# Ordering of the Pool engine's constant fills at the start of the attention block

A Trainium2 kernel in raw Bass, reviewed for correctness before it was run.

## The reference

~~~python
import numpy as np
import jax
import jax.numpy as jnp
def _softmax(x, axis=-1):
    return jax.nn.softmax(x, axis=axis)
def _gelu(x):
    return jax.nn.gelu(x, approximate=True)
def _silu(x):
    return jax.nn.silu(x)
def _sigmoid(x):
    return jax.nn.sigmoid(x)
def _layernorm(x, axis=-1, eps=1e-05):
    m = jnp.mean(x, axis=axis, keepdims=True)
    v = jnp.var(x, axis=axis, keepdims=True)
    return (x - m) / jnp.sqrt(v + eps)
def _scatter_add(tgt, idx, src, axis=0):
    return tgt.at[idx].add(src)
def _segment_sum(src, seg, n):
    return jax.ops.segment_sum(src, seg, n)
kernel_name = 'mk_prb_d1_jaxref_r4_c99b77'
def setup_inputs(seed: int=0):
    np.random.seed(seed)
    _w = jnp.asarray
    def _L0_attn_setup():
        import jax, jax.numpy as jnp
        import numpy as np
        HIDDEN = 256
        HEADS = 16
        HEAD_DIM = HIDDEN // HEADS
        SCALE = HEAD_DIM ** (-0.5)
        key = jax.random.key(seed)
        ks = jax.random.split(key, 9)
        init = 1.0 / np.sqrt(HIDDEN)
        hidden_states = jax.random.normal(ks[0], (8, 256, HIDDEN), dtype=jnp.float32)
        def lin(k):
            kw, kb = jax.random.split(k)
            W = jax.random.uniform(kw, (HIDDEN, HIDDEN), jnp.float32, -init, init)
            b = jax.random.uniform(kb, (HIDDEN,), jnp.float32, -init, init)
            return (W, b)
        Wq, bq = lin(ks[1])
        Wk, bk = lin(ks[2])
        Wv, bv = lin(ks[3])
        Wo, bo = lin(ks[4])
        return {'hidden_states': hidden_states, 'Wq': Wq, 'bq': bq, 'Wk': Wk, 'bk': bk, 'Wv': Wv, 'bv': bv, 'Wo': Wo, 'bo': bo}
    _L0_attn_in = _L0_attn_setup()
    def _L0_ffn_setup():
        import jax, jax.numpy as jnp
        import numpy as np
        N_EXPERTS = 16
        TOPK = 2
        CAPACITY_FACTOR = 1.0
        EPS_GATE = 1e-06
        LN_EPS = 1e-05
        key = jax.random.key(seed)
        ks = jax.random.split(key, 8)
        B, S, D, F, E = (4, 512, 256, 1024, N_EXPERTS)
        Fp = F // E
        s = 0.02
        return {'x': jax.random.normal(ks[0], (B, S, D), dtype=jnp.float32), 'wg': s * jax.random.normal(ks[1], (D, E), dtype=jnp.float32), 'bg': jnp.zeros((E,), dtype=jnp.float32), 'w1': s * jax.random.normal(ks[2], (E, D, Fp), dtype=jnp.float32), 'b1': jnp.zeros((E, Fp), dtype=jnp.float32), 'w2': s * jax.random.normal(ks[3], (E, Fp, D), dtype=jnp.float32), 'b2': jnp.zeros((E, D), dtype=jnp.float32), 'gamma': jnp.ones((D,), dtype=jnp.float32), 'beta': jnp.zeros((D,), dtype=jnp.float32)}
    _L0_ffn_in = _L0_ffn_setup()
    _d = {'L0_attn_hidden_states': _L0_attn_in['hidden_states'], 'L0_attn_Wq': _L0_attn_in['Wq'], 'L0_attn_bq': _L0_attn_in['bq'], 'L0_attn_Wk': _L0_attn_in['Wk'], 'L0_attn_bk': _L0_attn_in['bk'], 'L0_attn_Wv': _L0_attn_in['Wv'], 'L0_attn_bv': _L0_attn_in['bv'], 'L0_attn_Wo': _L0_attn_in['Wo'], 'L0_attn_bo': _L0_attn_in['bo'], 'L0_ffn_wg': _L0_ffn_in['wg'], 'L0_ffn_bg': _L0_ffn_in['bg'], 'L0_ffn_w1': _L0_ffn_in['w1'], 'L0_ffn_b1': _L0_ffn_in['b1'], 'L0_ffn_w2': _L0_ffn_in['w2'], 'L0_ffn_b2': _L0_ffn_in['b2'], 'L0_ffn_gamma': _L0_ffn_in['gamma'], 'L0_ffn_beta': _L0_ffn_in['beta']}
    _x0 = _d['L0_attn_hidden_states']
    _d['L0_attn_hidden_states'] = jax.random.normal(jax.random.fold_in(jax.random.key(seed), 1), (4, 2048, 256), dtype=_x0.dtype)
    del _x0
    return _d
def reference(L0_attn_hidden_states, L0_attn_Wq, L0_attn_bq, L0_attn_Wk, L0_attn_bk, L0_attn_Wv, L0_attn_bv, L0_attn_Wo, L0_attn_bo, L0_ffn_wg, L0_ffn_bg, L0_ffn_w1, L0_ffn_b1, L0_ffn_w2, L0_ffn_b2, L0_ffn_gamma, L0_ffn_beta):
    def _L0_attn_ref(hidden_states, Wq, bq, Wk, bk, Wv, bv, Wo, bo):
        import jax, jax.numpy as jnp
        import numpy as np
        HIDDEN = 256
        HEADS = 16
        HEAD_DIM = HIDDEN // HEADS
        SCALE = HEAD_DIM ** (-0.5)
        b, s, d = hidden_states.shape
        q = (hidden_states @ Wq.T + bq).reshape(b, s, HEADS, HEAD_DIM)
        k = (hidden_states @ Wk.T + bk).reshape(b, s, HEADS, HEAD_DIM)
        v = (hidden_states @ Wv.T + bv).reshape(b, s, HEADS, HEAD_DIM)
        q = q * SCALE
        scores = jnp.einsum('bqhd,bkhd->bhqk', q, k)
        probs = jax.nn.softmax(scores.astype(jnp.float32), axis=-1).astype(scores.dtype)
        out = jnp.einsum('bhqk,bkhd->bqhd', probs, v).reshape(b, s, d)
        return out @ Wo.T + bo
    def _L0_ffn_ref(x, wg, bg, w1, b1, w2, b2, gamma, beta):
        import jax, jax.numpy as jnp
        import numpy as np
        N_EXPERTS = 16
        TOPK = 2
        CAPACITY_FACTOR = 1.0
        EPS_GATE = 1e-06
        LN_EPS = 1e-05
        B, S, D = x.shape
        E = wg.shape[1]
        capacity = int(CAPACITY_FACTOR * B)
        scores = jax.nn.softmax(x @ wg + bg, axis=-1)
        _, top_i = jax.lax.top_k(scores, TOPK)
        mask = jax.nn.one_hot(top_i, E, dtype=scores.dtype).sum(-2)
        masked = scores * mask
        denom = masked.sum(0, keepdims=True) + EPS_GATE
        route = masked / denom * capacity
        route_e = jnp.transpose(route, (2, 0, 1))
        max_len = S // 2
        _, seq_ids = jax.lax.top_k(route_e, max_len)
        seq_ids = jnp.sort(seq_ids, axis=-1)
        b_idx = jnp.arange(B)[None, :, None]
        xg = x[b_idx, seq_ids]
        h = jnp.einsum('ebld,edf->eblf', xg, w1) + b1[:, None, None, :]
        h = jax.nn.gelu(h, approximate=False)
        out = jnp.einsum('eblf,efd->ebld', h, w2) + b2[:, None, None, :]
        outs = jnp.zeros_like(x).at[b_idx, seq_ids].add(out)
        z = x + outs
        mu = z.mean(-1, keepdims=True)
        var = ((z - mu) ** 2).mean(-1, keepdims=True)
        return (z - mu) / jnp.sqrt(var + LN_EPS) * gamma + beta
    x = L0_attn_hidden_states
    xn = _layernorm(x, axis=-1)
    x = x + _L0_attn_ref(xn, L0_attn_Wq, L0_attn_bq, L0_attn_Wk, L0_attn_bk, L0_attn_Wv, L0_attn_bv, L0_attn_Wo, L0_attn_bo) + _L0_ffn_ref(xn, L0_ffn_wg, L0_ffn_bg, L0_ffn_w1, L0_ffn_b1, L0_ffn_w2, L0_ffn_b2, L0_ffn_gamma, L0_ffn_beta)
    return x
_drawn_inputs = setup_inputs
def setup_inputs(seed=0):
    import zlib
    import numpy as np
    out = dict(_drawn_inputs(seed))
    spreads = {'L0_ffn_bg': (0.0, 0.757),
     'L0_ffn_b1': (0.0, 2.0),
     'L0_ffn_b2': (0.0, 0.321),
     'L0_ffn_gamma': (1.0, 0.6),
     'L0_ffn_beta': (0.0, 0.8)}
    factors = {'L0_attn_Wq': 8.0,
     'L0_attn_bq': 8.0,
     'L0_attn_Wk': 8.0,
     'L0_attn_bk': 64.0,
     'L0_attn_Wv': 8.0,
     'L0_attn_bv': 5.15,
     'L0_attn_Wo': 4.423,
     'L0_attn_bo': 17.111,
     'L0_ffn_wg': 4.862,
     'L0_ffn_w1': 7.169,
     'L0_ffn_w2': 3.164}
    for name, (base, spread) in spreads.items():
        noise = np.random.default_rng([zlib.crc32(name.encode()), seed]).standard_normal(out[name].shape)
        drawn = base * np.exp(spread * noise) if base else spread * noise
        out[name] = jnp.asarray(drawn.astype(out[name].dtype))
    for name, factor in factors.items():
        out[name] = (out[name] * factor).astype(out[name].dtype)
    return out
~~~

## The kernel before

This version failed with a data race:

~~~text
RaceCondition: Serialization hazard (Pool instruction with Q7 core 0 writing SBUF partitions 96-111 then Pool instruction with Q7 core 6 writing SBUF partitions 96-111): the earlier instruction is Pool instruction #327 and engine Pool is only synchronized with Pool instructions through #326 when the current instruction issues; two Q7 cores both reading, or both writing, the same 16 SBUF partitions at the same time can corrupt data and hang the Pool engine (seen on trn2 hardware). Make the Pool engine wait for the earlier instruction's completion before it issues the current one.
Earlier instruction:
I-3045 :  PL Memset out=[dt.float32@prob0_set+196608:[[2048, 32], [1, 2048]]] mode=Const constant=1065353216  update:S[a_ones_set]++1
Current instruction:
I-3046 :  PL Memset out=[dt.float32@v_head0_set:[[512, 128], [1, 512]]] mode=Const constant=1065353216  update:S[a_ones_set]++1
~~~

Parts that the change does not touch are left out, as marked.

~~~python
from contextlib import ExitStack
import concourse.bass as bass
from concourse import mybir
from concourse.alu_op_type import AluOpType as ALU
F32 = mybir.dt.float32
BF16 = mybir.dt.bfloat16
I32 = mybir.dt.int32
F32R = mybir.dt.float32r
RING = 4
ACT = mybir.ActivationFunctionType
AX = mybir.AxisListType
ds = bass.ds
P = 128
B, S, D = 4, 2048, 256
H = 16
HD = D // H
E, F = 16, 64
TOPK_TOKENS = S // 2
TOKENS = B * S
TILES = TOKENS // P
BLK = 512
TPB = BLK // P
NBLK = TOKENS // BLK
BPS = S // BLK
ST = S // P
KC = D // P
EP = E // 2
HEADS = B * H
EPS_LN, EPS_GATE = 1e-5, 1e-6
SCALE = float(HD) ** -0.5
PARTS = 3
FEAT = 3 * HD
LOWER, UPPER = 0, 64
SHIFT = 2
VW = 32
# ... lines 36 to 45 left out
def build(nc, x, wqT, wkT, wvT, woT, bq, bk, bv, bo, wg, bg, w1, b1, w2, b2, gamma, beta, out):
    top = ExitStack()
    with top:
        def sb(name, shape, dt=F32, ctx=top):
            return ctx.enter_context(nc.sbuf_tensor(name, shape, dt))
        def ps(name, shape, ctx):
            return ctx.enter_context(nc.psum_tensor(name, shape, F32))
        def sem(name):
            return top.enter_context(nc.semaphore(name))
        q_parts = nc.dram_tensor("q_parts", [2, B * D, S], F32).ap()
        k_parts = nc.dram_tensor("k_parts", [2, B * D, S], F32).ap()
        att_dram = nc.dram_tensor("att_dram", [HEADS, P, BLK], F32).ap()
        mask_b = nc.dram_tensor("mask_b", [B * E, S], BF16).ap()
        inverse_dram = nc.dram_tensor("inverse_dram", [HEADS * BPS, PARTS, BLK], BF16).ap()
# ... lines 60 to 277 left out
def project(nc, sem, sb, ps, t):
    M = 2 * KC
# ... lines 280 to 308 left out
    TOP = 30
# ... lines 310 to 317 left out
    with nc.Block() as block:
# ... lines 319 to 377 left out
        def _(dve):
# ... lines 379 to 424 left out
            STEP, UNROLL = 3, 3
            UPPER = TOP - 15
# ... lines 427 to 440 left out
def experts(nc, sem, sb, ps, t):
    QTR = EP // 4
# ... lines 443 to 462 left out
    AHEAD = 2
# ... lines 464 to 560 left out
                pe.wait_ge(loaded, (blk + 1) * 32)
                for k in range(TPB):
                    pe.matmul(o_ps[k], mask_rows[:, k * P:(k + 1) * P], t["b2_rows"][:, :],
                              start=False, stop=True).then_inc(summed, 1)
            for e in range(AHEAD):
                hide(0, 0, e)
            with pe.Fori(0, NBLK // 2 - 1) as i:
                for u in range(2):
                    block_step(i * 2 + u, u)
            for u in range(2):
                block_step(NBLK - 2 + u, u, following=(u == 0))
        @block.scalar
        def _(act):
            act.activation(t["warm"][:, :], t["ident"][:, 0:1], ACT.Gelu)
            act.sem_inc(gelu, 2)
            act.sem_inc(split, 2)
            def round_xn(blk, u):
                act.activation(xn_hi[u][:, :], xn(blk), ACT.Copy).then_inc(xn_rounded, 1)
            def hidden_units(blk, e):
                n = blk * EP + e
                act.wait_ge(hidden, n + 1)
                act.wait_ge(split, n + 1)
                act.activation(g[e % 2][:, :], h_ps[e % 2][:, :], ACT.Gelu, bias=t["b1_col"][:, e:e + 1]).then_inc(gelu, 1)
                act.wait_ge(gated, n + 1)
                act.wait_ge(used, n + 1)
                act.activation(g_hi[e % 2][:, :], g[e % 2][:, :], ACT.Copy).then_inc(rounded, 1)
            def block_step(blk, u, following=True):
                for e in range(EP):
                    hidden_units(blk, e)
                    if following and e == 1:
                        act.wait_ge(hidden, blk * EP)
                        round_xn(blk + 1, 1 - u)
            round_xn(0, 0)
            for k, piece in enumerate(pieces):
                act.wait_ge(piece_in[k], 16 * len(piece))
                for src, hi, lo in piece:
                    ins = act.activation(hi, src, ACT.Copy)
                ins.then_inc(piece_rounded, 1)
            act.wait_ge(piece_split, 5)
            block_step(0, 0)
            with act.Fori(0, NBLK // 2 - 1) as i:
                for u in range(2):
                    block_step(i * 2 + 1 + u, 1 - u)
            block_step(NBLK - 1, 1, following=False)
        @block.vector
        def _(dve):
            dve.sem_inc(z_done, TPB)
            def gate(blk, e):
                q = e // QTR
                if e % QTR == 0:
                    dve.wait_ge(masks_in[q % 2], (blk * 2 + q // 2 + 1) * 32)
                dve.wait_ge(gelu, blk * EP + e + 3)
                dve.tensor_tensor(g[e % 2][:, :], g[e % 2][:, :], mask_bc[q % 2][:, e % QTR, :], ALU.mult).then_inc(gated, 1)
            def renormalise(blk):
                dve.wait_ge(loaded, (blk + 1) * 32)
                for k in range(TPB):
                    st = stats[:, ds(blk * TPB + k, 1), :].rearrange("p n s -> p (n s)")
                    ins = dve.tensor_scalar(z[:, k, :], x_in[:, k, :], st[:, 0:1], st[:, 1:2], ALU.subtract, ALU.mult)
                ins.then_inc(renormed, 1)
                dve.wait_ge(renormed, blk + 1)
                dve.tensor_tensor(x_in[:, :, :], x_in[:, :, :], t["shift_bc"][:, :].unsqueeze(1).broadcast_to([P, TPB, D]),
                                  ALU.add).then_inc(shifted, 1)
            def add_sum(blk):
                for k in range(TPB):
                    dve.wait_ge(summed, blk * TPB + k + 1)
                    dve.tensor_tensor(z[:, k, :], z[:, k, :], o_ps[k], ALU.add).then_inc(z_done, 1)
            def statistics(blk):
                dve.wait_ge(z_done, blk * TPB + 2 * TPB)
                for k in range(TPB):
                    ins = dve.bn_stats(bn[:, k, :], z[:, k, :])
                ins.then_inc(bn_done, 1)
                wait_apart(dve, bn_done, blk + 1, t["passed"][0])
                for k in range(TPB):
                    ins = dve.bn_aggr(mv[:, k, :], bn[:, k, :])
                ins.then_inc(mv_done, 1)
            def scale(blk):
                dve.wait_ge(rstd_done, blk + 1)
                for k in range(TPB):
                    ins = dve.tensor_scalar(z[:, k, :], z[:, k, :], mv[:, k, 0:1], rstd[:, k:k + 1], ALU.subtract, ALU.mult)
                ins.then_inc(normed, 1)
            def times_gamma(blk):
                dve.wait_ge(normed, blk + 1)
                dve.tensor_tensor(z[:, :, :], z[:, :, :], t["gamma_bc"][:, :].unsqueeze(1).broadcast_to([P, TPB, D]),
                                  ALU.mult).then_inc(scaled, 1)
            def split_xn(blk, u):
                dve.wait_ge(xn_rounded, blk + 1)
                dve.tensor_tensor(xn_lo[u][:, :], xn(blk), xn_hi[u][:, :].bitcast(F32), ALU.subtract).then_inc(xn_split, 1)
            def gates(blk, u, last=True, following=True):
                for e in range(EP):
                    gate(blk, e)
                    if last and e == AHEAD - 1:
                        add_sum(blk - 1)
                        statistics(blk - 1)
                    if last and e == AHEAD:
                        scale(blk - 1)
                    if last and e == AHEAD + 1:
                        times_gamma(blk - 1)
                    if following and e == AHEAD + 2:
                        split_xn(blk + 1, 1 - u)
                    if e == EP - 1:
                        renormalise(blk)
            split_xn(0, 0)
            for k, piece in enumerate(pieces):
                dve.wait_ge(piece_rounded, k + 1)
                for src, hi, lo in piece:
                    ins = dve.tensor_tensor(lo, src, hi.bitcast(F32), ALU.subtract)
                ins.then_inc(piece_split, 1)
            dve.wait_ge(piece_split, 6)
            gates(0, 0, last=False)
            with dve.Fori(0, NBLK // 2 - 1) as i:
                for u in range(2):
                    gates(i * 2 + 1 + u, 1 - u)
            gates(NBLK - 1, 1, following=False)
            add_sum(NBLK - 1)
            statistics(NBLK - 1)
            scale(NBLK - 1)
            times_gamma(NBLK - 1)
        @block.gpsimd
        def _(pool):
            pool.sem_inc(based, 2)
            def split_units(blk, e):
                n = blk * EP + e
                pool.wait_ge(rounded, n + 1)
                pool.tensor_tensor(g_lo[e % 2][:, :], g[e % 2][:, :], g_hi[e % 2][:, :].bitcast(F32), ALU.subtract).then_inc(split, 1)
            def invert(blk):
                chain = Chain(pool, pool_chain, blk)
                wait_apart(pool, mv_done, blk + 1, t["passed"][2])
                chain(pool.tensor_scalar(var[:, :], mv[:, :, 1], EPS_LN, None, ALU.add))
                pool.tensor_tensor(rstd[:, :], var[:, :], t["minus_half"][:, :], ALU.pow).then_inc(rstd_done, 1)
            def finish(blk):
                pool.wait_ge(shifted, blk + 1)
                pool.wait_ge(scaled, blk + 1)
                pool.tensor_tensor(tok_all[:, ds(blk, 1), :].rearrange("p n (k d) -> p (n k) d", k=TPB),
                                   z[:, :, :], x_in[:, :, :], ALU.add).then_inc(based, 1)
            def block_step(blk, last=True):
                for e in range(EP):
                    split_units(blk, e)
                    if last and e == AHEAD - 1:
                        invert(blk - 1)
                    if last and e == AHEAD + 1:
                        finish(blk - 1)
            block_step(0, last=False)
            with pool.Fori(1, NBLK) as blk:
                block_step(blk)
            invert(NBLK - 1)
            finish(NBLK - 1)
def attend(nc, sem, sb, ps, t):
    R = 3
    U = 6
    QB = S // BLK
    PAIRS = ST * 2
    EARLY = 10
    TURN_AT, TURN_AFTER = 13, 1
    LAG = 2
    SLOTS = ST * QB + 1
    LOADS = 4
    ROUNDS = (HEADS - 4) // U
    q_feat = [sb(f"q_feat{r}", [P, S], F32R) for r in range(2)]
    k_feat = [sb(f"k_feat{r}", [P, S], F32R) for r in range(2)]
    prob = [sb(f"prob{r}", [P, S]) for r in range(R)]
    v_head = [sb(f"v_head{r}", [P, ST, VW]) for r in range(R)]
    att = [sb(f"att{r}", [P, BLK]) for r in range(2)]
    half_max = [sb(f"half_max{r}", [P, ST, 2]) for r in range(R)]
    row_max = [sb(f"row_max{r}", [P, ST]) for r in range(R)]
    shift = sb("shift", [P, SHIFT, ST], F32R)
    shift_t = sb("shift_t", [SHIFT * ST, P], F32R)
    s_ps = [ps(f"s_ps{r}", [P, BLK]) for r in range(R)]
    m_ps = [ps(f"m_ps{r}", [P, 2 * BLK]) for r in range(2)]
    a_ps = ps("a_ps", [P, BLK])
    LOW, UP = slice(LOWER, LOWER + FEAT), slice(UPPER, UPPER + FEAT + SHIFT)
    SHIFT_ROWS = slice(UPPER + FEAT, UPPER + FEAT + SHIFT)
    fed_low = [sem(f"a_fed_low{r}") for r in range(2)]
    fed_up = [sem(f"a_fed_up{r}") for r in range(2)]
    piece = sem("a_piece")
    maxed = sem("a_maxed")
    row_maxed = sem("a_row_maxed")
    shift_rounded = sem("a_shift_rounded")
    shift_done = sem("a_shift")
    shift_read = sem("a_shift_read")
    shift_in = sem("a_shift_in")
    scored = sem("a_scored")
    exped = sem("a_exped")
    weighed = sem("a_weighed")
    v_ready = sem("a_v_ready")
    att_read = sem("a_att_read")
    att_out = [sem(f"a_att_out{r}") for r in range(2)]
    sums_in, sums_inverted, sem_inv_chain = sem("a_sums_in"), sem("a_sums_inverted"), sem("a_inv_chain")
    sums = t["num_ring"][0][:, 0, :]
    spread_f, spread_chain = prob[2][0:H * PARTS, 0:D], sem("a_spread")
    ones_set, ones_made = sem("a_ones_set"), sem("a_ones_made")
    def slot(g, kt, qb, turn=True):
        return 1 + g * SLOTS + kt * QB + qb + (turn and (kt, qb) > (TURN_AT, TURN_AFTER))
    def turn_slot(g):
        return 1 + g * SLOTS + TURN_AT * QB + TURN_AFTER + 1
    def tile(g, kt):
        return g * ST + kt
    with nc.Block() as block:
        @block.gpsimd
        def _(pool):
            pool.memset(prob[0][96:P, :], 1.0).then_inc(ones_set, 1)
            for r in range(R):
                pool.memset(v_head[r][:, :, :], 1.0).then_inc(ones_set, 1)
            pool.wait_ge(ones_set, 1 + R)
            pool.memset(spread_f, 1.0).then_inc(spread_chain, 1)
            pool.wait_ge(spread_chain, 1)
            pool.affine_select(out=spread_f, in_=spread_f, compare_op=ALU.is_ge, fill=0.0, base=0,
                               pattern=[[-PARTS, H], [0, HD]], channel_multiplier=1).then_inc(spread_chain, 1)
            pool.wait_ge(spread_chain, 2)
            pool.affine_select(out=spread_f, in_=spread_f, compare_op=ALU.is_ge, fill=0.0, base=PARTS - 1,
                               pattern=[[PARTS, H], [0, HD]], channel_multiplier=-1).then_inc(spread_chain, 1)
            pool.wait_ge(spread_chain, 3)
            pool.tensor_copy(t["spread"][:, :], spread_f).then_inc(spread_chain, 1)
            pool.wait_ge(spread_chain, 4)
            def copy_v(n, r):
                pool.tensor_copy(v_head[r][:, :, 0:HD],
                                 t["v_all"][:, :, :, :, :].rearrange("p b h s d -> p (b h) s d")[:, ds(n, 1)].rearrange("p n s d -> p (n s) d")
                                 ).then_inc(v_ready, 1)
            def split_shift(n, r):
                pool.wait_ge(shift_rounded, n + 1)
                pool.tensor_tensor(shift[:, 1, :], row_max[r][:, :], shift[:, 0, :].bitcast(F32), ALU.subtract).then_inc(shift_done, 1)
            for n in range(R):
                copy_v(n, n)
            split_shift(0, 0)
            def step(g, r, following=True, more=True):
                if more:
                    pool.wait_ge(weighed, tile(g, 0) + R)
                    copy_v(g + 2, (r + 2) % R)
                if following:
                    split_shift(g + 1, (r + 1) % R)
            step(0, 0, more=False)
            with pool.Fori(0, ROUNDS) as i:
                for r in range(1, U + 1):
                    step(i * U + r, r)
            for g in range(1 + ROUNDS * U, HEADS):
                step(g, g, following=g + 1 < HEADS, more=g + 2 < HEADS)
        @block.sync
        def _(sp):
            def feed(n, u, where, done):
                q, k = (t[w][:, ds(n * HD, HD), :] for w in ("q_parts", "k_parts"))
                pair, single = slice(where, where + 2 * HD), slice(where + 2 * HD, where + FEAT)
                sp.dma_start(q_feat[u][pair, :].bitcast(F32), q).then_inc(done[u], 16)
                sp.dma_start(k_feat[u][pair, :].bitcast(F32), k[0:1].broadcast_to([2, HD, S])).then_inc(done[u], 16)
                sp.dma_start(q_feat[u][single, :].bitcast(F32), q[0:1].rearrange("k d s -> (k d) s")).then_inc(done[u], 16)
                sp.dma_start(k_feat[u][single, :].bitcast(F32), k[1:2].rearrange("k d s -> (k d) s")).then_inc(done[u], 16)
            def put_shift(n, u):
                sp.wait_ge(shift_read, n + 1)
                sp.dma_start(q_feat[u][SHIFT_ROWS, :].bitcast(F32).rearrange("k (q p) -> k q p", p=P),
                             shift_t[:, :].bitcast(F32)).then_inc(shift_in, 16)
            def put_att(g, r):
                sp.wait_ge(att_read, g + 2)
                sp.dma_start(t["att_dram"][ds(g, 1)].rearrange("n p s -> (n p) s"), att[r][:, :]).then_inc(att_out[r], 16)
            for r in range(2):
                sp.sem_inc(att_out[r], 16)
            for n in range(2):
                feed(n, n, LOWER, fed_low)
            sp.wait_ge(ones_made, 2)
            feed(0, 0, UPPER, fed_up)
            sp.wait_ge(piece, PAIRS)
            feed(2, 0, LOWER, fed_low)
            put_shift(0, 0)
            def step(g, r, first=False, following=True, third=True):
                if following:
                    if not first:
                        sp.wait_ge(scored, slot(g, 0, 0))
                    feed(g + 1, (r + 1) % 2, UPPER, fed_up)
                if not first:
                    put_att(g - 1, (r - 1) % 2)
                if following:
                    put_shift(g + 1, (r + 1) % 2)
                if third:
                    sp.wait_ge(piece, (g + 2) * PAIRS)
                    feed(g + 3, (r + 3) % 2, LOWER, fed_low)
            step(0, 0, first=True)
            with sp.Fori(0, ROUNDS) as i:
                for r in range(1, U + 1):
                    step(i * U + r, r)
            for g in range(1 + ROUNDS * U, HEADS):
                step(g, g, following=g + 1 < HEADS, third=False)
                if g == HEADS - 3:
                    for u in range(2):
                        sp.wait_ge(att_out[u], 16 * (HEADS // 4 + 1))
                    sp.dma_start(sums, sum_rows(t, 0)).then_inc(sums_in, 16)
            sp.dma_start(t["woT_sb"][:, :, :], t["woT"].rearrange("(c p) n -> p c n", p=P)).then_inc(t["out_loaded"][0], 16)
            sp.wait_ge(sums_inverted, 1)
            sp.dma_start(t["inverse_dram"][0:P], t["inv_parts"][:, :, :]).then_inc(sums_in, 16)
            sp.wait_ge(sums_in, 32)
            load_block(sp, t, 0, 0)
            put_att(HEADS - 1, (HEADS - 1) % 2)
            for u in range(2):
                sp.wait_ge(att_out[u], 16 * (HEADS // 2 + 1))
        @block.scalar
        def _(act):
            act.sem_inc(exped, R)
            act.sem_inc(att_read, 1)
            act.wait_ge(ones_set, 1)
            act.wait_ge(spread_chain, 4)
            for u in range(2):
                act.activation(k_feat[u][96:P, :], prob[0][96:P, :], ACT.Copy).then_inc(ones_made, 1)
            def exp(g, r, kt, qb, turn):
                if qb == 0:
                    act.wait_ge(weighed, tile(g, kt) + 1)
                act.wait_ge(scored, slot(g, kt, qb, turn) + 1)
                act.activation(prob[tile(r, kt) % R][:, qb * BLK:(qb + 1) * BLK], s_ps[slot(r, kt, qb, turn) % R][:, :],
                               ACT.Exp).then_inc(exped, 1)
            def round_shift(n, r):
                act.wait_ge(row_maxed, n + 1)
                act.activation(shift[:, 0, :], row_max[r % R][:, :], ACT.Copy).then_inc(shift_rounded, 1)
            def read_shift(n, c, u, first=False):
                act.wait_ge(scored, c + 1)
                if not first:
                    act.wait_ge(shift_in, n * 16)
                act.activation(shift_t[:, :], s_ps[u][0:SHIFT * ST, 0:P], ACT.Copy).then_inc(exped, 1)
                act.sem_inc(shift_read, 1)
            def collect(g, it, r):
                act.wait_ge(weighed, tile(g + 1, 0) + R)
                act.wait_ge(att_out[r % 2], (it * (U // 2) + r // 2) * 16 + 16)
                act.activation(att[r % 2][:, :], a_ps[:, :], ACT.Copy).then_inc(att_read, 1)
            def step(g, it, r, first=False, following=True):
                for kt in range(ST):
                    for qb in range(QB):
                        exp(g, r, kt, qb, following)
                        if following and (kt, qb) == (TURN_AT - 1, QB - 2):
                            round_shift(g + 1, r + 1)
                        if following and (kt, qb) == (TURN_AT, TURN_AFTER):
                            read_shift(g + 1, turn_slot(g), turn_slot(r) % R)
                    if kt == LAG - 1 and not first:
                        collect(g - 1, it, r - 1)
            round_shift(0, 0)
            read_shift(0, 0, 0, first=True)
            step(0, 0, 0, first=True)
            with act.Fori(0, ROUNDS) as i:
                for r in range(1, U + 1):
                    step(i * U + r, i, r)
            for g in range(1 + ROUNDS * U, HEADS):
                step(g, 0, g, following=g + 1 < HEADS)
            collect(HEADS - 1, 0, HEADS - 1)
        @block.tensor
        def _(pe):
            pe.sem_inc(weighed, R)
            def wait_fed(n_r, it, done):
                pe.wait_ge(done[n_r % 2], (it * (U // 2) + n_r // 2 + 1) * 16 * LOADS)
            def pass1(n, it, r, p, k):
                if k == 0:
                    if p == 0:
                        wait_fed(r, it, fed_low)
                    pe.wait_ge(maxed, n * PAIRS + p + 1)
                qt, half = divmod(p, 2)
                key = half * 2 * BLK + k * BLK
                ins = pe.matmul(m_ps[p % 2][:, k * BLK:(k + 1) * BLK], q_feat[r % 2][LOW, qt * P:(qt + 1) * P],
                                k_feat[r % 2][LOW, key:key + BLK], start=True, stop=True)
                if k == 1:
                    ins.then_inc(piece, 1)
            def turn(n, c, u):
                pe.wait_ge(exped, c + 1)
                wait_apart(pe, shift_done, n + 1, t["passed"][1])
                pe.transpose(s_ps[u][0:SHIFT * ST, 0:P], shift[:, :, :].rearrange("p k q -> p (k q)").bitcast(F32),
                             t["ident"][:, :]).then_inc(scored, 1)
            def score(g, it, r, kt, qb, turn):
                if (kt, qb) == (0, 0):
                    wait_fed(r, it, fed_up)
                    pe.wait_ge(shift_in, (g + 1) * 16)
                pe.wait_ge(exped, slot(g, kt, qb, turn) + 1)
                pe.matmul(s_ps[slot(r, kt, qb, turn) % R][:, :], k_feat[r % 2][UP, kt * P:(kt + 1) * P],
                          q_feat[r % 2][UP, qb * BLK:(qb + 1) * BLK], start=True, stop=True).then_inc(scored, 1)
            def weigh(g, r, kt, turn):
                if kt == 0:
                    pe.wait_ge(v_ready, g + 1)
                    pe.wait_ge(att_read, g + 1)
                pe.wait_ge(exped, slot(g, kt, QB - 1, turn) + 1 + R)
                for qb in range(QB):
                    ins = pe.matmul(a_ps[qb * VW:(qb + 1) * VW, :], v_head[r % R][:, kt, :],
                                    prob[tile(r, kt) % R][:, qb * BLK:(qb + 1) * BLK],
                                    start=(kt == 0), stop=(kt == ST - 1))
                ins.then_inc(weighed, 1)
            def step(g, it, r, first=False, following=True, after=True):
                def half(kt, k):
                    p = 2 * kt + EARLY + k
                    if p < PAIRS and following:
                        return lambda j: pass1(g + 1, it, r + 1, p, j)
                    if p >= PAIRS and after:
                        return lambda j: pass1(g + 2, it, r + 2, p - PAIRS, j)
                    return lambda j: None
                for kt in range(ST):
                    a, b = half(kt, 0), half(kt, 1)
                    score(g, it, r, kt, 0, following)
                    a(0)
                    a(1)
                    score(g, it, r, kt, 1, following)
                    if following and kt == TURN_AT:
                        turn(g + 1, turn_slot(g), turn_slot(r) % R)
                    if kt >= LAG:
                        weigh(g, r, kt - LAG, following)
                    elif not first:
                        weigh(g - 1, r - 1, ST + kt - LAG, True)
                    score(g, it, r, kt, 2, following)
                    b(0)
                    b(1)
                    score(g, it, r, kt, 3, following)
            for p in range(PAIRS):
                for k in range(2):
                    pass1(0, 0, 0, p, k)
# ... lines 962 to 1010 left out
def output(nc, sem, sb, ps, t):
    AHEAD = 2
# ... lines 1013 to 1018 left out
    LOADS = KC + 1
# ... lines 1020 to 1145 left out
def kernel(**inputs):
# ... lines 1147 to 1164 left out
    args = {k: nc.dram_tensor(f"in_{k}", v.shape, F32, kind="ExternalInput").ap() for k, v in a.items()}
    args["out"] = nc.dram_tensor("out", (TOKENS, D), F32, kind="ExternalOutput").ap()
# ... lines 1167 to 1170 left out
~~~

## The change

At the start of `attend` the Pool engine fills a strip of `prob[0]` with ones for the key features, fills the three `v_head` buffers with ones for the softmax sums, and builds the `spread` selection matrix. The change makes Pool wait for the 32-partition strip to complete before it issues the 128-partition fills. No two Q7 cores then write the same partitions at once, and the rest of the pipeline stays as it was.

~~~diff
--- before.py
+++ after.py
@@ -757,8 +757,9 @@
     with nc.Block() as block:
         @block.gpsimd
         def _(pool):
             pool.memset(prob[0][96:P, :], 1.0).then_inc(ones_set, 1)
+            pool.wait_ge(ones_set, 1)
             for r in range(R):
                 pool.memset(v_head[r][:, :, :], 1.0).then_inc(ones_set, 1)
             pool.wait_ge(ones_set, 1 + R)
             pool.memset(spread_f, 1.0).then_inc(spread_chain, 1)
~~~

## The check

The check is the build for the chip, then a run in the instruction-level simulator with its race detector on. The run must end, and the outputs must be finite and agree with the reference within bounds. The ways it can end:

A. it passes
B. a data race: two accesses to the same memory (SBUF, PSUM or DRAM) that nothing orders, a PSUM bank conflict among them
C. a semaphore race: a wait that different increments can meet, or an increment or clear that is not ordered with a wait and can change what the wait sees
D. deadlock or hang: instructions wait on each other for ever, whether the build finds the cycle, the simulator stops, or the run times out
E. NaN or inf turns up in an output or on the way
F. wrong values: finite, but they differ from the reference by more than the check allows
G. a read of memory that was never written or still holds another tile's data, or an access out of bounds
H. the build refuses the kernel: no space, an operand or instruction that the hardware rules do not allow, or a check of the builder such as low-precision accumulation
I. the chip stops the program with an error

## The review, before the run

**The reported hazard.** `pool.memset(prob[0][96:P, :], 1.0)` starts at partition 96, and the message says Q7 core 0 writes partitions 96-111. The next fill, `v_head[0]`, covers 128 partitions, so core 6 writes 96-111. The new `pool.wait_ge(ones_set, 1)` waits on the strip's own completion increment, which is what the message asks for. The Trainium skill's GPSIMD page gives the same cure where a Pool instruction reads partitions that a different core wrote in the preceding one: a wait on the producer's completion semaphore.

**The other Pool pairs.**
- The three `v_head` fills all span 128 partitions, so each core meets only its own 16. They also write different tensors.
- `pool.wait_ge(ones_set, 1 + R)` needs all four increments. It separates the `v_head` fills from the 48-partition `spread_f` fill and from the later `copy_v`.
- `spread_chain` is waited at 1, 2, 3 and 4, once after each of its four instructions.
- `copy_v` and `split_shift` are both 128 partitions wide, so the core assignment is the same.

**`ones_set` counts.** Pool holds increments 2 to 4 until it has seen 1. ACT's `act.wait_ge(ones_set, 1)` can therefore be met first only by the strip. The strip waits for nothing later, so the new wait closes no cycle.

**Use of the ones.** ACT copies the strip into `k_feat[u][96:P, :]`. SP waits `ones_made` at 2 before the UPPER feed overwrites rows 64-111, which leaves rows 112-113 as ones. The early LOWER feeds touch rows 0-47 only. The first `exp` into `prob[0]` follows through `ones_made`, `fed_up` and `scored`. `prob[2]` as scratch is released by `act.wait_ge(spread_chain, 4)`.

**`v_head` reuse.** At step g, Pool waits `weighed` at 16g+3. The initial 3 plus 16g weighs means head g-1 is finished, and its buffer takes head g+2. `v_ready` then reaches g+3, which is what `weigh` of head g+2 wants.

**`prob` and PSUM rings.**
- `exp` waits `weighed` at tile+1, so tile-3 has been consumed.
- `score` waits `exped` at slot+1, so slot-3 has been read.
- A round of six heads is 390 slots and 96 tiles, both multiples of 3, so the static indices hold across trips.
- The turn slot sits after (13, 1) on both PE and ACT.
- PSUM banks are 3 + 4 + 1 = 8. `a_ps` is reused only after `att_read` reaches g+1.

**DMA semaphores.**
- SP's `scored` wait at 1+65g covers head g-1's last slot, 65g, before its UPPER rows are refilled.
- The LOWER refill waits `piece` at 32(g+2), when pass 1 of head g+1 is complete.
- `collect` waits for the previous store of the same parity, so `att_out` never has two stores in flight. The final value is 16·33 per parity.
- `shift_in` has one transfer per head, and the next `shift_t` write waits for it.

**Loop coverage.** `ROUNDS` is 10, so heads 0, 1-60 and 61-63 are covered on Pool, SP and ACT. The last `copy_v` is head 63, and the last LOWER feed is head 63 at g = 60.

**Build and numerics.** The previous version built and reached this block in the simulator. One wait changes no operand, space or value. Both selects keep 3h ≤ row ≤ 3h+2, which is the intended block pattern.

**Least trust.** `read_shift` puts the activation's completion on `exped`, then signals SP with a separate `act.sem_inc(shift_read, 1)`. SP reads `shift_t` on that signal. If the increment carries only issue order, it does not cover the activation, and the store would be a race. The PSUM page warns of this for sequencer-only increments, though the code shown does not say how `sem_inc` is lowered here. The change does not touch this path. The previous run stopped before reaching it, so neither it nor the rest of `attend` and `output`, part of which is not shown, is proven by that run.

Chances: A 0.72, B 0.13, C 0.04, D 0.03, E 0.01, F 0.04, G 0.01, H 0.01, I 0.01.

Forecast: A

## The result

The version failed with a data race.

~~~text
RaceCondition: Single-core race (core 0)
READ(shift_t) without proper synchronization with prior op WRITE(shift_t) which is Activation instruction #492, but this READ is only synchronized with Activation instructions through #491. The current op is SDMA packets on HWDGE queue of SP (qSPDynamicHW) engines 0,1 (#266 on engine 0).
Prior Instruction I-3512 : ACT Activation wait:S[a_scored]>=1 out=[dt.float32r@shift_t_set:[[128, 32], [1, 128]]] in=[dt.float32@s_ps0_set:[[512, 32], [1, 128]], 0, 1, 0] func=ActivationFunctionType.Copy  update:S[a_exped]++1
Current Instruction I-3204 :  SP DMACopy wait:S[a_shift_read]>=1 out=[dt.float32@q_feat0_set+229376:[[2048, 2], [128, 16], [1, 128]]] in=[dt.float32@shift_t_set:[[128, 32], [1, 1], [1, 128]]] queue=qSPDynamicHW mode=Copy oob_is_err=True cce_op=AluOpType.bypass single_packet=False ant_dge_precooked=False  update:S[a_shift_in]+=16
~~~

## The repair

A later version passed the same check. Against the failing version:

~~~diff
--- before.py
+++ after.py
@@ -730,19 +730,18 @@
     LOW, UP = slice(LOWER, LOWER + FEAT), slice(UPPER, UPPER + FEAT + SHIFT)
     SHIFT_ROWS = slice(UPPER + FEAT, UPPER + FEAT + SHIFT)
     fed_low = [sem(f"a_fed_low{r}") for r in range(2)]
     fed_up = [sem(f"a_fed_up{r}") for r in range(2)]
     piece = sem("a_piece")
     maxed = sem("a_maxed")
     row_maxed = sem("a_row_maxed")
     shift_rounded = sem("a_shift_rounded")
     shift_done = sem("a_shift")
-    shift_read = sem("a_shift_read")
     shift_in = sem("a_shift_in")
     scored = sem("a_scored")
     exped = sem("a_exped")
     weighed = sem("a_weighed")
     v_ready = sem("a_v_ready")
     att_read = sem("a_att_read")
     att_out = [sem(f"a_att_out{r}") for r in range(2)]
     sums_in, sums_inverted, sem_inv_chain = sem("a_sums_in"), sem("a_sums_inverted"), sem("a_inv_chain")
     sums = t["num_ring"][0][:, 0, :]
@@ -797,20 +796,20 @@
         @block.sync
         def _(sp):
             def feed(n, u, where, done):
                 q, k = (t[w][:, ds(n * HD, HD), :] for w in ("q_parts", "k_parts"))
                 pair, single = slice(where, where + 2 * HD), slice(where + 2 * HD, where + FEAT)
                 sp.dma_start(q_feat[u][pair, :].bitcast(F32), q).then_inc(done[u], 16)
                 sp.dma_start(k_feat[u][pair, :].bitcast(F32), k[0:1].broadcast_to([2, HD, S])).then_inc(done[u], 16)
                 sp.dma_start(q_feat[u][single, :].bitcast(F32), q[0:1].rearrange("k d s -> (k d) s")).then_inc(done[u], 16)
                 sp.dma_start(k_feat[u][single, :].bitcast(F32), k[1:2].rearrange("k d s -> (k d) s")).then_inc(done[u], 16)
-            def put_shift(n, u):
-                sp.wait_ge(shift_read, n + 1)
+            def put_shift(c, u):
+                sp.wait_ge(exped, c + 1 + R)
                 sp.dma_start(q_feat[u][SHIFT_ROWS, :].bitcast(F32).rearrange("k (q p) -> k q p", p=P),
                              shift_t[:, :].bitcast(F32)).then_inc(shift_in, 16)
             def put_att(g, r):
                 sp.wait_ge(att_read, g + 2)
                 sp.dma_start(t["att_dram"][ds(g, 1)].rearrange("n p s -> (n p) s"), att[r][:, :]).then_inc(att_out[r], 16)
             for r in range(2):
                 sp.sem_inc(att_out[r], 16)
             for n in range(2):
                 feed(n, n, LOWER, fed_low)
@@ -821,19 +820,19 @@
             put_shift(0, 0)
             def step(g, r, first=False, following=True, third=True):
                 if following:
                     if not first:
                         sp.wait_ge(scored, slot(g, 0, 0))
                     feed(g + 1, (r + 1) % 2, UPPER, fed_up)
                 if not first:
                     put_att(g - 1, (r - 1) % 2)
                 if following:
-                    put_shift(g + 1, (r + 1) % 2)
+                    put_shift(turn_slot(g), (r + 1) % 2)
                 if third:
                     sp.wait_ge(piece, (g + 2) * PAIRS)
                     feed(g + 3, (r + 3) % 2, LOWER, fed_low)
             step(0, 0, first=True)
             with sp.Fori(0, ROUNDS) as i:
                 for r in range(1, U + 1):
                     step(i * U + r, r)
             for g in range(1 + ROUNDS * U, HEADS):
                 step(g, g, following=g + 1 < HEADS, third=False)
@@ -865,19 +864,18 @@
                                ACT.Exp).then_inc(exped, 1)
             def round_shift(n, r):
                 act.wait_ge(row_maxed, n + 1)
                 act.activation(shift[:, 0, :], row_max[r % R][:, :], ACT.Copy).then_inc(shift_rounded, 1)
             def read_shift(n, c, u, first=False):
                 act.wait_ge(scored, c + 1)
                 if not first:
                     act.wait_ge(shift_in, n * 16)
                 act.activation(shift_t[:, :], s_ps[u][0:SHIFT * ST, 0:P], ACT.Copy).then_inc(exped, 1)
-                act.sem_inc(shift_read, 1)
             def collect(g, it, r):
                 act.wait_ge(weighed, tile(g + 1, 0) + R)
                 act.wait_ge(att_out[r % 2], (it * (U // 2) + r // 2) * 16 + 16)
                 act.activation(att[r % 2][:, :], a_ps[:, :], ACT.Copy).then_inc(att_read, 1)
             def step(g, it, r, first=False, following=True):
                 for kt in range(ST):
                     for qb in range(QB):
                         exp(g, r, kt, qb, following)
                         if following and (kt, qb) == (TURN_AT - 1, QB - 2):
~~~

## Which parts matter

Each of these was run through the same check:

- only the part of the repair at lines 806 to 807 (from `def put_shift(n, u):`) of the failing version: failed with a data race ("RaceCondition: Single-core race (core 0) / WRITE(shift_t) without proper synchronization with prior op READ(shift_t) that updates a_shift_in to 32, but this WRITE only waited on a_shift_in >= 16. The prior op is SDMA packets on HWDGE queue of SP (qSPDynamicHW) engines 0,1 (#271 on engine 0). / Prior Instruction I-3210 :  SP DMACopy wait:S[a_exped]>=5 out=[dt.float32@q_feat1_set+229376:[[2048, 2], [128, 16], [1, 128]]] in=[dt.float32@shift_t_set:[[128, 32], [1, 1], [1, 128]]] queue=qSPDynamicHW mode=Copy oob_is_err=True cce_op=AluOpType.bypass single_pack")
- only the part of the repair at lines 830 to 830 (from `put_shift(g + 1, (r + 1) % 2)`) of the failing version: failed with a data race, as before
- only the part of the repair at lines 874 to 874 (from `act.sem_inc(shift_read, 1)`) of the failing version: deadlocked ("DeadlockException: Deadlock detected! / simulate(): machine quiescent with 22 timeline(s) still parked — deadlock: /   core 0 I-10567: parked on SemWait { wait: SyncWait { sync_type: semaphore, id: 177, ant_name: Some("a_piece"), wait_mode: sem_ge_imm, wait_value: Some(43), wait_reg: None }, receive_overhead_ns: 7 }")
- the repair without its part at lines 739 to 739 (from `shift_read = sem("a_shift_read")`) of the failing version: passed the check
- the repair without its part at lines 830 to 830 (from `put_shift(g + 1, (r + 1) % 2)`) of the failing version: failed with a data race ("RaceCondition: Single-core race (core 0) / WRITE(shift_t) without proper synchronization with prior op READ(shift_t) that updates a_shift_in to 32, but this WRITE only waited on a_shift_in >= 16. The prior op is SDMA packets on HWDGE queue of SP (qSPDynamicHW) engines 0,1 (#271 on engine 0). / Prior Instruction I-3210 :  SP DMACopy wait:S[a_exped]>=5 out=[dt.float32@q_feat1_set+229376:[[2048, 2], [128, 16], [1, 128]]] in=[dt.float32@shift_t_set:[[128, 32], [1, 1], [1, 128]]] queue=qSPDynamicHW mode=Copy oob_is_err=True cce_op=AluOpType.bypass single_pack")

## Why

**The fault.** `read_shift` signals twice. The activation that fills `shift_t` carries `.then_inc(exped, 1)`. The signal that SP waits for is a separate instruction on the next line, `act.sem_inc(shift_read, 1)`. It is not attached to the activation, so it says nothing about that activation's completion. `put_shift` then waits on `sp.wait_ge(shift_read, n + 1)` and reads `shift_t` by DMA.

**The message.** The current op waits on `S[a_shift_read]>=1` and writes `q_feat0_set+229376`. That offset is 112 · 2048, and row 112 is `UPPER + FEAT`, so this is `put_shift(0, 0)`. The prior op waits on `S[a_scored]>=1` and copies `s_ps0` to `shift_t`, which is `read_shift(0, 0, 0, first=True)`.

ACT's preceding activation in code order is the one in `round_shift(0, 0)`. Its completion reaches ACT back through `shift_rounded`, `shift_done`, the transpose and `scored`. That fits "only synchronized with Activation instructions through #491". Nothing SP waited for covers #492 itself.

**The change under review.** It added `pool.wait_ge(ones_set, 1)`. The earlier Pool message does not return, and the passing version keeps the wait. The `shift_read` lines already stood in the version before, which stopped at the Pool fills first.

**The repair.** It makes SP wait for the increment the activation already carries: `sp.wait_ge(exped, c + 1 + R)`. `exped` starts at R = 3 and gains one per slot in ACT's order, so after slot c it stands at c + 1 + 3.
- The first call has c = 0 and waits for 4.
- For g = 0, `turn_slot(0)` is 1 + 13·4 + 1 + 1 = 55, and the wait is 59, which slot 55's own activation brings about.

This is a cure, because the wait is now met only by completion of the write.

**Which parts matter.**
- Lines 806–807 and 830 belong together. With only 806–807, the call still passes `g + 1`. For g = 0 the wait is 1 + 1 + 3 = 5, as the message prints, and the first `exp` meets it, 54 slots early. The DMA for head 1 may then read `shift_t` before `read_shift` for head 1 has written it. That write waits only for `shift_in` at 16, while this DMA brings it to 32, hence the reported race. By this arithmetic the DMA could carry the previous head's shift; no run shows the values. The repair without 830 fails with the same message.
- Line 830 alone leaves `put_shift(0, 0)` on `shift_read`, and the race stays as before.
- Line 874 alone removes the only increment of `shift_read`. In SP's code `put_shift(0, 0)` stands before `step(0, 0, first=True)`; it waits for ever, and `shift_in` stays 0. In PE's `step`, `score` at (0, 0), which waits for `shift_in` at 16, stands before `a(0)`. That first `a(0)` is pass-1 pair `EARLY` = 10 of head 1, piece 32 + 10 + 1 = 43, the value in the message. The message does not name the engine parked on it, and the PE lines that issue the first ten pairs are left out.
- Line 739, the declaration, has nothing to do with it: the repair without it passed.
- Read from the code, removing `act.sem_inc(shift_read, 1)` is only tidying once nobody waits on it. The repair with that line kept was not run.

**Not settled.** The runs do not show whether the DMA read stale bytes, since the detector stopped the run first.

## On a chip

It may do harm: the Trainium skill's "PSUM — Partial Sum Buffer" page says a sequencer-only increment can fire while the preceding engine instruction is still in flight, and if the bare `sem_inc` lowers to that class the DMA could copy unwritten or previous-head shift values into `q_feat` with no error raised. The shift is one value per query and cancels against the softmax sums, so the attention is spoilt where the wrong shift is not finite or is far enough off for `exp` to overflow or underflow. How often the DMA's start delay would hide this on a chip is shown nowhere.

## The review in hindsight

The review named the cause exactly: `read_shift` puts completion on `exped`, "then signals SP with a separate `act.sem_inc(shift_read, 1)`". It still gave B 0.13 and chose A.

The step that went wrong is the weight given to two remarks that are true as written: "though the code shown does not say how `sem_inc` is lowered here. The change does not touch this path." The first half left open how `sem_inc` is lowered, yet the code showed enough to expect the race. The activation has one completion increment, and it goes to `exped`; `shift_read` gets nothing from it. Elsewhere in the printed part of `attend` a bare `sem_inc` only hands out starting credits (`exped`, `att_read`, `att_out`, `weighed`), and every other data hand-over printed there uses `.then_inc`. This line was the exception.

The second half has no weight, because the review itself says the previous run "stopped before reaching it". An untouched path after the old failure point had never been checked by that run, as the review's next words grant; its chances did not follow them.

The line "`shift_in` has one transfer per head, and the next `shift_t` write waits for it" closed only write-after-read on `shift_t`. Read-after-write was left with the doubtful signal.

Its reading of the changed line was right: the Pool hazard did not come back.

## What to carry to other kernels

Data should be published by an increment attached to the instruction that writes it, to a later compute instruction of the same engine, or to a drain behind it; a bare `sem_inc` on the next line should not be taken for a completion signal, even on the same engine. When a fix clears the first race, treat all code past the old stopping point as unchecked and trace each hand-over in both directions, write before read and read before rewrite. When a wait is moved to another semaphore, recount its argument at every call: here, for head 1, the new wait with the old argument could be met 54 slots too early.
